# Residual Gelu MLP with shared and per-batch expert output columns

A Trainium2 kernel in raw Bass, and a series of changes to it. Each change is traced through the code, then its result is given.

For each of 16 batches the kernel computes a hidden layer of 2048 units in 16 tiles, applies Gelu, and accumulates 384 shared and 128 expert output columns, to which biases and the input are added. Every fp32 operand is split into a float32r high part, written by Scalar, and a low part, subtracted by Vector, and each product is three matmuls. Sync loads `w` through the four-slot ring `w_raw` during batch 0, and loads the expert that `idx` names and the input for each batch. PE runs `layer1` for tile m into one of four `h_ps` banks and `layer2` for tile m - 2 into the four `out_ps` banks. Counting semaphores such as `w_lo_done`, `h_lo_done`, `layer2_done` and `e_loaded` order the engines, and each engine runs its own instruction stream.

## The reference

~~~python
import numpy as np
import jax
import jax.numpy as jnp
def _softmax(x, axis=-1):
    return jax.nn.softmax(x, axis=axis)
def _gelu(x):
    return jax.nn.gelu(x, approximate=True)
def _silu(x):
    return jax.nn.silu(x)
def _sigmoid(x):
    return jax.nn.sigmoid(x)
def _layernorm(x, axis=-1, eps=1e-05):
    m = jnp.mean(x, axis=axis, keepdims=True)
    v = jnp.var(x, axis=axis, keepdims=True)
    return (x - m) / jnp.sqrt(v + eps)
def _scatter_add(tgt, idx, src, axis=0):
    return tgt.at[idx].add(src)
def _segment_sum(src, seg, n):
    return jax.ops.segment_sum(src, seg, n)
kernel_name = 'mk_cond_resid_d1_seqx_r2_4b7b71'
def setup_inputs(seed: int=0):
    np.random.seed(seed)
    _w = jnp.asarray
    def _rec_inputs():
        import jax
        import jax.numpy as jnp
        _rk = jax.random.key(seed)
        x = -0.000125 + 0.9999 * jax.random.normal(jax.random.fold_in(_rk, 1), (16, 512, 512), jnp.float32)
        _lenS = 512 - jax.random.randint(jax.random.fold_in(_rk, 7), (16,), 0, max(1, 512 // 4) + 1, jnp.int32)
        _lenS2 = 512 - jax.random.randint(jax.random.fold_in(_rk, 8), (16,), 0, max(1, 512 // 4) + 1, jnp.int32)
        itok_B_0_7 = jax.random.randint(jax.random.fold_in(_rk, 11), (16,), 0, 8, jnp.int32)
        return (x, itok_B_0_7)
    x, itok_B_0_7 = _rec_inputs()
    def _L0_cond_setup():
        import jax, jax.numpy as jnp
        import numpy as np
        IN, HID, OUT, PART, E = (512, 2048, 512, 128, 8)
        B, N = (16, 1024)
        key = jax.random.key(seed)
        ks = jax.random.split(key, 8)
        s1 = 1.0 / np.sqrt(IN)
        s2 = 1.0 / np.sqrt(HID)
        return {'x': jax.random.normal(ks[0], (B, N, IN), dtype=jnp.float32), 'indices': jax.random.randint(ks[1], (B,), 0, E, dtype=jnp.int64), 'W1': jax.random.uniform(ks[2], (IN, HID), jnp.float32, -s1, s1), 'b1': jax.random.uniform(ks[3], (HID,), jnp.float32, -s1, s1), 'W2': jax.random.uniform(ks[4], (HID, OUT - PART), jnp.float32, -s2, s2), 'b2': jax.random.uniform(ks[5], (OUT - PART,), jnp.float32, -s2, s2), 'We': jax.random.uniform(ks[6], (E, HID, PART), jnp.float32, -s2, s2), 'be': jax.random.uniform(ks[7], (E, PART), jnp.float32, -s2, s2)}
    _L0_cond_all = _L0_cond_setup()
    _L0_cond_in = {k: v for k, v in _L0_cond_all.items() if k in ('W1', 'b1', 'W2', 'b2', 'We', 'be')}
    del _L0_cond_all
    return {'x': x, 'itok_B_0_7': itok_B_0_7, 'L0_cond_W1': _L0_cond_in['W1'], 'L0_cond_b1': _L0_cond_in['b1'], 'L0_cond_W2': _L0_cond_in['W2'], 'L0_cond_b2': _L0_cond_in['b2'], 'L0_cond_We': _L0_cond_in['We'], 'L0_cond_be': _L0_cond_in['be']}
def reference(x, itok_B_0_7, L0_cond_W1, L0_cond_b1, L0_cond_W2, L0_cond_b2, L0_cond_We, L0_cond_be):
    import jax
    import jax.numpy as jnp
    def _L0_cond_ref(x, indices, W1, b1, W2, b2, We, be):
        import jax, jax.numpy as jnp
        import numpy as np
        IN, HID, OUT, PART, E = (512, 2048, 512, 128, 8)
        B, N = (16, 1024)
        h = jax.nn.gelu(jnp.einsum('bni,ih->bnh', x, W1) + b1, approximate=False)
        shared_x = jnp.einsum('bnh,ho->bno', h, W2) + b2
        We_sel = We[indices]
        be_sel = be[indices]
        expert_x = jnp.einsum('bnh,bhp->bnp', h, We_sel) + be_sel[:, None, :]
        return jnp.concatenate([shared_x, expert_x], axis=-1)
    x = x + _L0_cond_ref(x, itok_B_0_7, L0_cond_W1, L0_cond_b1, L0_cond_W2, L0_cond_b2, L0_cond_We, L0_cond_be)
    return x
_drawn_inputs = setup_inputs
def setup_inputs(seed=0):
    import zlib
    import numpy as np
    out = dict(_drawn_inputs(seed))
    spreads = {}
    factors = {'L0_cond_b1': 6.363, 'L0_cond_b2': 4.872, 'L0_cond_be': 8.0}
    for name, (base, spread) in spreads.items():
        noise = np.random.default_rng([zlib.crc32(name.encode()), seed]).standard_normal(out[name].shape)
        drawn = base * np.exp(spread * noise) if base else spread * noise
        out[name] = jnp.asarray(drawn.astype(out[name].dtype))
    for name, factor in factors.items():
        out[name] = (out[name] * factor).astype(out[name].dtype)
    return out
~~~

## The kernel

This version passes the check below.

~~~python
from contextlib import ExitStack
import concourse.bass as bass
from concourse import mybir
P = 128
B, N, IN, HID, OUT = 16, 512, 512, 2048, 512
PART, E = 128, 8
SHARED = OUT - PART
KC = IN // P
HT = HID // P
OT = OUT // P
ST = SHARED // P
WCOLS = IN + SHARED
W_RING = 4
H_BANKS = 4
HF_RING = 2
H_RING = 3
LAG = 2
EG = 4
GT = HT // EG
EARLY_W = W_RING + LAG + GT
F32 = mybir.dt.float32
F32R = mybir.dt.float32r
I32 = mybir.dt.int32
ALU = mybir.AluOpType
ACT = mybir.ActivationFunctionType
def build(nc, x, idx, w, we, b1, b2, be, out):
    with ExitStack() as ctx:
        def sb(name, shape, dt):
            return ctx.enter_context(nc.sbuf_tensor(name, shape, dt))
        def sem(name):
            return ctx.enter_context(nc.semaphore(name))
        w_hi = sb("w_hi", [P, HT, WCOLS], F32R)
        w_lo = sb("w_lo", [P, HT, WCOLS], F32R)
        e_hi = sb("e_hi", [P, EG, GT * PART], F32R)
        e_lo = sb("e_lo", [P, EG, GT * PART], F32R)
        w_raw = sb("w_raw", [P, W_RING, WCOLS], F32)
        e_raw = sb("e_raw", [P, EG, GT * PART], F32)
        x_raw = sb("x_raw", [P, 2, KC, N], F32)
        x_hi = sb("x_hi", [P, KC, N], F32R)
        x_lo = sb("x_lo", [P, KC, N], F32R)
        h_f32 = sb("h_f32", [P, HF_RING, N], F32)
        h_hi = sb("h_hi", [P, H_RING, N], F32R)
        h_lo = sb("h_lo", [P, H_RING, N], F32R)
        out_sb = sb("out_sb", [P, OT, N], F32)
        b1_sb = sb("b1_sb", [P, HT], F32)
        b2_sb = sb("b2_sb", [P, ST], F32)
        be_sb = sb("be_sb", [P, 2], F32)
        h_ps = ctx.enter_context(nc.psum_tensor("h_ps", [P, H_BANKS, N], F32))
        out_ps = ctx.enter_context(nc.psum_tensor("out_ps", [P, OT, N], F32))
        first_x_loaded = [sem(f"first_x_loaded{k}") for k in range(KC)]
        x_loaded = [sem("x_loaded_even"), sem("x_loaded_odd")]
        w_loaded = [sem(f"w_loaded{r}") for r in range(W_RING)]
        e_loaded = sem("e_loaded")
        biases_loaded = sem("biases_loaded")
        out_stored = [sem(f"out_stored{o}") for o in range(OT)]
        x_hi_done = sem("x_hi_done")
        x_lo_done = sem("x_lo_done")
        w_hi_done = sem("w_hi_done")
        w_lo_done = sem("w_lo_done")
        e_hi_done = sem("e_hi_done")
        e_lo_done = sem("e_lo_done")
        h_hi_done = sem("h_hi_done")
        h_lo_done = sem("h_lo_done")
        layer1_done = sem("layer1_done")
        layer2_done = sem("layer2_done")
        out_summed = sem("out_summed")
        out_ready = sem("out_ready")
        block = ctx.enter_context(nc.Block())
        def x_full(b, par):
            return 8 * b + 8 * par
        @block.sync
        def _(sp):
            def load_w(m):
                if m >= W_RING:
                    sp.wait_ge(w_lo_done, m - W_RING + 1)
                sp.dma_start(w_raw[:, m % W_RING, :], w[m]).then_inc(w_loaded[m % W_RING], 16)
            def load_x(b, par):
                sp.dma_start(x_raw[:, par], x[bass.ds(b, 1)].rearrange("a p k n -> (a p) k n")).then_inc(x_loaded[par], 16)
            def expert_of(b):
                return sp.value_load(idx[0:1, bass.ds(b, 1)], min_val=0, max_val=E - 1)
            def load_expert(e, par):
                sp.dma_start(e_raw[:, :, :],
                             we[bass.ds(e, 1)].rearrange("a p (g n) -> (a p) g n", g=EG)).then_inc(e_loaded, 16)
                sp.dma_start(be_sb[:, par:par + 1],
                             be[bass.ds(e, 1)].rearrange("a p n -> (a p) n")).then_inc(e_loaded, 16)
            def store(b):
                for o in range(OT):
                    sp.wait_ge(out_ready, OT * b + o + 1)
                    sp.dma_start(out[bass.ds(b, 1), o].rearrange("a p n -> (a p) n"),
                                 out_sb[:, o, :]).then_inc(out_stored[o], 16)
            sp.dma_start(x_raw[:, 0, 0], x[0, :, 0]).then_inc(first_x_loaded[0], 16)
            load_w(0)
            for k in range(1, KC):
                sp.dma_start(x_raw[:, 0, k], x[0, :, k]).then_inc(first_x_loaded[k], 16)
            sp.dma_start(b1_sb[:, :], b1).then_inc(biases_loaded, 16)
            load_w(1)
            load_expert(expert_of(0), 0)
            for m in range(2, W_RING):
                load_w(m)
            sp.dma_start(b2_sb[:, :], b2).then_inc(biases_loaded, 16)
            for m in range(W_RING, EARLY_W):
                load_w(m)
            e = expert_of(1)
            sp.wait_ge(e_lo_done, EG)
            load_expert(e, 1)
            for m in range(EARLY_W, HT):
                load_w(m)
            load_x(1, 1)
            store(0)
            with sp.Fori(0, B // 2 - 1) as pair:
                for par in (1, 0):
                    b = 2 * pair + 2 - par
                    sp.wait_ge(out_ready, OT * b)
                    load_x(b + 1, 1 - par)
                    e = expert_of(b + 1)
                    sp.wait_ge(e_lo_done, EG * b + EG)
                    load_expert(e, 1 - par)
                    store(b)
            store(B - 1)
            for o in range(OT):
                sp.wait_ge(out_stored[o], 16 * B)
        @block.scalar
        def _(act):
            def x_split(b, par, k):
                if isinstance(b, int) and b == 0:
                    act.wait_ge(first_x_loaded[k], 16)
                elif k == 0:
                    act.wait_ge(x_loaded[par], x_full(b, par))
                    act.wait_ge(layer1_done, HT * b)
                nc.scalar.activation(x_hi[:, k], x_raw[:, par, k], ACT.Copy).then_inc(x_hi_done, 1)
            def w_split(m):
                act.wait_ge(w_loaded[m % W_RING], 16 * (m // W_RING + 1))
                nc.scalar.activation(w_hi[:, m], w_raw[:, m % W_RING], ACT.Copy).then_inc(w_hi_done, 1)
            def e_split(b, g, first=False):
                act.wait_ge(e_loaded, 32 * b + 32)
                if not first:
                    if g < EG - 1:
                        act.wait_ge(layer2_done, (HT - 1) * (b - 1) + GT * (g + 1))
                    else:
                        act.wait_ge(out_summed, OT * b)
                nc.scalar.activation(e_hi[:, g], e_raw[:, g], ACT.Copy).then_inc(e_hi_done, 1)
            def gelu(b, m):
                act.wait_ge(layer1_done, HT * b + m + 1)
                if m >= HF_RING:
                    act.wait_ge(h_lo_done, HT * b + m - HF_RING + 1)
                if m >= H_RING:
                    act.wait_ge(layer2_done, (HT - 1) * b + m - H_RING + 1)
                bank, bias = h_ps[:, m % H_BANKS], b1_sb[:, m:m + 1]
                nc.scalar.activation(h_f32[:, m % HF_RING], bank, ACT.Gelu, bias=bias)
                nc.scalar.activation(h_hi[:, m % H_RING], bank, ACT.Gelu, bias=bias).then_inc(h_hi_done, 1)
            def batch(b, par, first=False, last=False):
                for m in range(HT):
                    gelu(b, m)
                    if first and m + LAG + 1 < HT:
                        w_split(m + LAG + 1)
                    if first and m in (1, 2):
                        e_split(b, m, first=True)
                    if m == 3:
                        e_split(b, EG - 1, first=first)
                    if m > 3 and m % GT == 3 and not last:
                        e_split(b + 1, m // GT - 1)
                if not last:
                    for k in range(KC):
                        x_split(b + 1, 1 - par, k)
            x_split(0, 0, 0)
            w_split(0)
            for k in range(1, KC):
                x_split(0, 0, k)
            w_split(1)
            e_split(0, 0, first=True)
            w_split(2)
            act.wait_ge(biases_loaded, 32)
            batch(0, 0, first=True)
            with act.Fori(0, B // 2 - 1) as pair:
                batch(2 * pair + 1, 1)
                batch(2 * pair + 2, 0)
            batch(B - 1, 1, last=True)
        @block.vector
        def _(dve):
            def x_split(b, par, k):
                dve.wait_ge(x_hi_done, KC * b + k + 1)
                nc.vector.tensor_tensor(x_lo[:, k], x_raw[:, par, k], x_hi[:, k].bitcast(F32),
                                        ALU.subtract).then_inc(x_lo_done, 1)
            def w_split(m):
                dve.wait_ge(w_hi_done, m + 1)
                nc.vector.tensor_tensor(w_lo[:, m], w_raw[:, m % W_RING], w_hi[:, m].bitcast(F32),
                                        ALU.subtract).then_inc(w_lo_done, 1)
            def e_split(b, g):
                dve.wait_ge(e_hi_done, EG * b + g + 1)
                nc.vector.tensor_tensor(e_lo[:, g], e_raw[:, g], e_hi[:, g].bitcast(F32),
                                        ALU.subtract).then_inc(e_lo_done, 1)
            def h_split(b, m):
                dve.wait_ge(h_hi_done, HT * b + m + 1)
                nc.vector.tensor_tensor(h_lo[:, m % H_RING], h_f32[:, m % HF_RING],
                                        h_hi[:, m % H_RING].bitcast(F32), ALU.subtract).then_inc(h_lo_done, 1)
            def finish(b, par, first=False):
                for o in range(OT):
                    dve.wait_ge(out_summed, OT * b + o + 1)
                    if not first:
                        dve.wait_ge(out_stored[o], 16 * b)
                    bias = b2_sb[:, o:o + 1] if o < ST else be_sb[:, par:par + 1]
                    nc.vector.scalar_tensor_tensor(out_sb[:, o], out_ps[:, o], bias, x_raw[:, par, o],
                                                   ALU.add, ALU.add).then_inc(out_ready, 1)
            def batch(b, par, first=False, last=False):
                for m in range(HT):
                    h_split(b, m)
                    if first and m + LAG + 1 < HT:
                        w_split(m + LAG + 1)
                    if first and m in (1, 2):
                        e_split(b, m)
                    if m == 3:
                        e_split(b, EG - 1)
                    if m > 3 and m % GT == 3 and not last:
                        e_split(b + 1, m // GT - 1)
                if not last:
                    for k in range(KC):
                        x_split(b + 1, 1 - par, k)
                finish(b, par, first)
            x_split(0, 0, 0)
            w_split(0)
            for k in range(1, KC):
                x_split(0, 0, k)
            w_split(1)
            e_split(0, 0)
            w_split(2)
            dve.wait_ge(biases_loaded, 32)
            batch(0, 0, first=True)
            with dve.Fori(0, B // 2 - 1) as pair:
                batch(2 * pair + 1, 1)
                batch(2 * pair + 2, 0)
            batch(B - 1, 1, last=True)
        @block.tensor
        def _(pe):
            def product(ps, hi, lo, v_hi, v_lo, start, stop):
                nc.tensor.matmul(ps, hi, v_hi, start=start, stop=False)
                nc.tensor.matmul(ps, hi, v_lo, start=False, stop=False)
                return nc.tensor.matmul(ps, lo, v_hi, start=False, stop=stop)
            def layer1(b, m, first):
                if first:
                    pe.wait_ge(w_lo_done, m + 1)
                if m >= H_BANKS:
                    pe.wait_ge(h_hi_done, HT * b + m - H_BANKS + 1)
                for k in range(KC):
                    if m == 0:
                        pe.wait_ge(x_lo_done, KC * b + k + 1)
                    c = slice(k * P, (k + 1) * P)
                    last = product(h_ps[:, m % H_BANKS], w_hi[:, m, c], w_lo[:, m, c],
                                   x_hi[:, k], x_lo[:, k], k == 0, k == KC - 1)
                last.then_inc(layer1_done, 1)
            def layer2(m, o):
                if o < ST:
                    hi, lo, c = w_hi[:, m], w_lo[:, m], slice(IN + o * P, IN + (o + 1) * P)
                else:
                    hi, lo, c = e_hi[:, m // GT], e_lo[:, m // GT], slice(m % GT * PART, (m % GT + 1) * PART)
                return product(out_ps[:, o], hi[:, c], lo[:, c], h_hi[:, m % H_RING], h_lo[:, m % H_RING],
                               m == 0, m == HT - 1)
            def layer2_inputs(b, m):
                pe.wait_ge(h_lo_done, HT * b + m + 1)
                if m % GT == 0:
                    pe.wait_ge(e_lo_done, EG * b + m // GT + 1)
            def batch(b, first=False):
                for m in range(HT):
                    layer1(b, m, first)
                    if m < LAG:
                        continue
                    layer2_inputs(b, m - LAG)
                    for o in range(OT):
                        if m == LAG and not first:
                            pe.wait_ge(out_ready, OT * (b - 1) + o + 1)
                        last = layer2(m - LAG, o)
                    last.then_inc(layer2_done, 1)
                layer2_inputs(b, HT - 2)
                for o in range(OT):
                    last = layer2(HT - 2, o)
                    if o == OT - 1:
                        last.then_inc(layer2_done, 1)
                    if o == 0:
                        layer2_inputs(b, HT - 1)
                    layer2(HT - 1, o).then_inc(out_summed, 1)
            batch(0, first=True)
            with pe.Fori(1, B) as b:
                batch(b)
def kernel(x, itok_B_0_7, L0_cond_W1, L0_cond_b1, L0_cond_W2, L0_cond_b2, L0_cond_We, L0_cond_be):
    import numpy as np
    import concourse.bacc as bacc
    from concourse.bass_utils import run_bass_kernel_spmd
    def rows(a, n):
        return np.asarray(a).reshape(n, P, -1)
    w1 = rows(L0_cond_W1, KC).reshape(KC, P, HT, P).transpose(2, 1, 0, 3).reshape(HT, P, IN)
    w2 = rows(L0_cond_W2, HT)
    arrays = {
        "x": np.asarray(x).reshape(B, N, KC, P).transpose(0, 3, 2, 1),
        "idx": np.asarray(itok_B_0_7).reshape(1, B),
        "w": np.concatenate([w1, w2], axis=2),
        "we": np.asarray(L0_cond_We).reshape(E, HT, P, PART).transpose(0, 2, 1, 3).reshape(E, P, HID),
        "b1": np.asarray(L0_cond_b1).reshape(HT, P).T,
        "b2": np.asarray(L0_cond_b2).reshape(ST, P).T,
        "be": np.asarray(L0_cond_be).reshape(E, P, 1),
    }
    arrays = {f"{k}_dram": np.ascontiguousarray(a) for k, a in arrays.items()}
    nc = bacc.Bacc("TRN2", target_bir_lowering=False, num_devices=1)
    args = [nc.dram_tensor(k, a.shape, mybir.dt.from_np(a.dtype), kind="ExternalInput").ap()
            for k, a in arrays.items()]
    out = nc.dram_tensor("out_dram", (B, OT, P, N), F32, kind="ExternalOutput").ap()
    build(nc, *args, out)
    got = run_bass_kernel_spmd(nc, [arrays], core_ids=[0]).results[0]["out_dram"]
    return got.transpose(0, 3, 1, 2).reshape(B, N, OUT)
~~~

## The check

Each version is built for the chip and then run in the instruction-level simulator with its race detector on. The run must end, and the outputs must be finite and agree with the reference within bounds. A version can fail by a data race (a PSUM bank conflict among them), a semaphore race, a deadlock, NaN or inf, wrong values, a read of memory that it has not written, or a refusal by the build. The simulator fills memory that was never written with NaN and refuses most reads of bytes that still belong to an earlier tile.

## Change 1, to the kernel above

~~~diff
--- before.py
+++ after.py
@@ -53,6 +53,7 @@
         e_loaded = sem("e_loaded")
         biases_loaded = sem("biases_loaded")
         out_stored = [sem(f"out_stored{o}") for o in range(OT)]
+        warm_zeroed = sem("warm_zeroed")
         x_hi_done = sem("x_hi_done")
         x_lo_done = sem("x_lo_done")
         w_hi_done = sem("w_hi_done")
@@ -72,7 +73,7 @@
         def _(sp):
             def load_w(m):
                 if m >= W_RING:
-                    sp.wait_ge(w_lo_done, m - W_RING + 1)
+                    sp.wait_ge(w_lo_done, m - W_RING + 2)
                 sp.dma_start(w_raw[:, m % W_RING, :], w[m]).then_inc(w_loaded[m % W_RING], 16)
             def load_x(b, par):
                 sp.dma_start(x_raw[:, par], x[bass.ds(b, 1)].rearrange("a p k n -> (a p) k n")).then_inc(x_loaded[par], 16)
~~~

The change declares a semaphore `warm_zeroed` and raises by one the `w_lo_done` count that `load_w` waits for before it refills a slot of `w_raw`. Two things are to be checked: whether each raised count is reached by splits that do not depend on the load being held, and whether it covers the last read of the slot being refilled.

For m from 4 to 15, `load_w(m)` now waits for `w_lo_done` at m - 2, the count that Vector's `w_split(m - 3)` brings. For m = 4, 5 and 6 these are tiles 1, 2 and 3, loaded without a wait. Beyond them, tile m - 3 is loaded earlier on sync and split in Vector's step m - 6, three steps before tile m is split. The last load ahead of `load_expert(e, 1)` is `load_w(9)`, which needs 7 from step 3, while `e_split(1, 0)` needs that expert only in step 7. The highest count is 13, of 16 raises. No raised count depends on the load it holds.

Slot `m % W_RING` last held tile m - 4. Vector's subtract of it waits for `w_hi_done` at m - 3, so Scalar's copy has read the slot by then, and the subtract is raise number m - 3 of `w_lo_done`. The Trainium skill, "PSUM — Partial Sum Buffer", gives Vector a strict FIFO queue, so m - 2 raises include that one. The slot is free when it is refilled.

Verdict: it passes the check.

Result: the version passed the check.

## Change 2, on top of change 1

~~~diff
--- before.py
+++ after.py
@@ -15,12 +15,13 @@
 HF_RING = 2
 H_RING = 3
 LAG = 2
+WARM = 10
 EG = 4
 GT = HT // EG
 EARLY_W = W_RING + LAG + GT
 F32 = mybir.dt.float32
 F32R = mybir.dt.float32r
-I32 = mybir.dt.int32
+BF16 = mybir.dt.bfloat16
 ALU = mybir.AluOpType
 ACT = mybir.ActivationFunctionType
 def build(nc, x, idx, w, we, b1, b2, be, out):
@@ -45,11 +46,14 @@
         b1_sb = sb("b1_sb", [P, HT], F32)
         b2_sb = sb("b2_sb", [P, ST], F32)
         be_sb = sb("be_sb", [P, 2], F32)
+        warm = sb("warm", [P, N], BF16)
+        gelu_warm = sb("gelu_warm", [P, 1], F32)
         h_ps = ctx.enter_context(nc.psum_tensor("h_ps", [P, H_BANKS, N], F32))
         out_ps = ctx.enter_context(nc.psum_tensor("out_ps", [P, OT, N], F32))
         first_x_loaded = [sem(f"first_x_loaded{k}") for k in range(KC)]
         x_loaded = [sem("x_loaded_even"), sem("x_loaded_odd")]
         w_loaded = [sem(f"w_loaded{r}") for r in range(W_RING)]
+        first_w2_loaded = sem("first_w2_loaded")
         e_loaded = sem("e_loaded")
         biases_loaded = sem("biases_loaded")
         out_stored = [sem(f"out_stored{o}") for o in range(OT)]
@@ -90,10 +94,11 @@
                     sp.dma_start(out[bass.ds(b, 1), o].rearrange("a p n -> (a p) n"),
                                  out_sb[:, o, :]).then_inc(out_stored[o], 16)
             sp.dma_start(x_raw[:, 0, 0], x[0, :, 0]).then_inc(first_x_loaded[0], 16)
-            load_w(0)
+            sp.dma_start(w_raw[:, 0, :IN], w[0, :, :IN]).then_inc(w_loaded[0], 16)
             for k in range(1, KC):
                 sp.dma_start(x_raw[:, 0, k], x[0, :, k]).then_inc(first_x_loaded[k], 16)
             sp.dma_start(b1_sb[:, :], b1).then_inc(biases_loaded, 16)
+            sp.dma_start(w_raw[:, 0, IN:], w[0, :, IN:]).then_inc(first_w2_loaded, 16)
             load_w(1)
             load_expert(expert_of(0), 0)
             for m in range(2, W_RING):
@@ -129,9 +134,12 @@
                     act.wait_ge(x_loaded[par], x_full(b, par))
                     act.wait_ge(layer1_done, HT * b)
                 nc.scalar.activation(x_hi[:, k], x_raw[:, par, k], ACT.Copy).then_inc(x_hi_done, 1)
-            def w_split(m):
-                act.wait_ge(w_loaded[m % W_RING], 16 * (m // W_RING + 1))
-                nc.scalar.activation(w_hi[:, m], w_raw[:, m % W_RING], ACT.Copy).then_inc(w_hi_done, 1)
+            def w_split(m, c=slice(0, WCOLS)):
+                if c.start:
+                    act.wait_ge(first_w2_loaded, 16)
+                else:
+                    act.wait_ge(w_loaded[m % W_RING], 16 * (m // W_RING + 1))
+                nc.scalar.activation(w_hi[:, m, c], w_raw[:, m % W_RING, c], ACT.Copy).then_inc(w_hi_done, 1)
             def e_split(b, g, first=False):
                 act.wait_ge(e_loaded, 32 * b + 32)
                 if not first:
@@ -163,10 +171,13 @@
                 if not last:
                     for k in range(KC):
                         x_split(b + 1, 1 - par, k)
+            act.wait_ge(warm_zeroed, 1)
+            nc.scalar.activation(gelu_warm[:, :], warm[:, 0:1], ACT.Gelu)
             x_split(0, 0, 0)
-            w_split(0)
+            w_split(0, slice(0, IN))
             for k in range(1, KC):
                 x_split(0, 0, k)
+            w_split(0, slice(IN, WCOLS))
             w_split(1)
             e_split(0, 0, first=True)
             w_split(2)
@@ -182,9 +193,9 @@
                 dve.wait_ge(x_hi_done, KC * b + k + 1)
                 nc.vector.tensor_tensor(x_lo[:, k], x_raw[:, par, k], x_hi[:, k].bitcast(F32),
                                         ALU.subtract).then_inc(x_lo_done, 1)
-            def w_split(m):
-                dve.wait_ge(w_hi_done, m + 1)
-                nc.vector.tensor_tensor(w_lo[:, m], w_raw[:, m % W_RING], w_hi[:, m].bitcast(F32),
+            def w_split(m, c=slice(0, WCOLS)):
+                dve.wait_ge(w_hi_done, 1 if c.stop == IN else m + 2)
+                nc.vector.tensor_tensor(w_lo[:, m, c], w_raw[:, m % W_RING, c], w_hi[:, m, c].bitcast(F32),
                                         ALU.subtract).then_inc(w_lo_done, 1)
             def e_split(b, g):
                 dve.wait_ge(e_hi_done, EG * b + g + 1)
@@ -217,10 +228,12 @@
                     for k in range(KC):
                         x_split(b + 1, 1 - par, k)
                 finish(b, par, first)
+            nc.vector.memset(warm[:, :], 0.0).then_inc(warm_zeroed, 1)
             x_split(0, 0, 0)
-            w_split(0)
+            w_split(0, slice(0, IN))
             for k in range(1, KC):
                 x_split(0, 0, k)
+            w_split(0, slice(IN, WCOLS))
             w_split(1)
             e_split(0, 0)
             w_split(2)
@@ -238,7 +251,7 @@
                 return nc.tensor.matmul(ps, lo, v_hi, start=False, stop=stop)
             def layer1(b, m, first):
                 if first:
-                    pe.wait_ge(w_lo_done, m + 1)
+                    pe.wait_ge(w_lo_done, m + 2 if m else 1)
                 if m >= H_BANKS:
                     pe.wait_ge(h_hi_done, HT * b + m - H_BANKS + 1)
                 for k in range(KC):
@@ -271,13 +284,18 @@
                         last = layer2(m - LAG, o)
                     last.then_inc(layer2_done, 1)
                 layer2_inputs(b, HT - 2)
-                for o in range(OT):
-                    last = layer2(HT - 2, o)
-                    if o == OT - 1:
-                        last.then_inc(layer2_done, 1)
-                    if o == 0:
+                for o in range(OT + LAG):
+                    if o < OT:
+                        last = layer2(HT - 2, o)
+                        if o == OT - 1:
+                            last.then_inc(layer2_done, 1)
+                    if o == LAG:
                         layer2_inputs(b, HT - 1)
-                    layer2(HT - 1, o).then_inc(out_summed, 1)
+                    if o >= LAG:
+                        layer2(HT - 1, o - LAG).then_inc(out_summed, 1)
+            pe.wait_ge(warm_zeroed, 1)
+            for _ in range(WARM):
+                nc.tensor.matmul(h_ps[:, H_BANKS - 1], warm[:, :P], warm[:, :], start=True, stop=True)
             batch(0, first=True)
             with pe.Fori(1, B) as b:
                 batch(b)
~~~

The change loads and splits tile 0 of `w` in two pieces, adds warm-up matmuls and a warm-up Gelu on a zeroed `warm`, and staggers the last `layer2` products. Two things are to be checked: whether the warm-up matmuls leave nothing in `h_ps[:, H_BANKS - 1]` that `layer1` would add to, and whether each `w_hi_done` and `w_lo_done` count covers the pieces its waiter needs.

Each `h_ps` slot is 512 fp32, one 2 KiB bank. The ten warm-up matmuls write products of the zeroed `warm` to bank 3, after waiting for the memset's `warm_zeroed`. `layer1(0, 3)` follows on PE, and its `k == 0` product has `start=True`. By the Trainium skill, "PSUM — Partial Sum Buffer", the first matmul of a group clears the bank's written bits and overwrites. `gelu(0, 3)` reads the bank at `layer1_done` 4, so nothing of the warm-up survives.

Scalar splits tile 0's `slice(0, IN)`, its `slice(IN, WCOLS)`, then tiles 1, 2 and on, so `w_hi_done` reads 1, 2, and m + 2 for tile m. Vector keeps that order and waits for 1 and m + 2. `layer1(0, 0)` needs only the first piece, count 1. `layer2(0, o)` follows `layer1(0, 2)`, which waited for 4, beyond the second piece's 2. `load_w(m)` waits for m - 2, the count of tile m - 4, and for m = 4 that is both pieces.

In the staggered tail `layer2(14, o)` is issued in iteration o and `layer2(15, o)` in iteration o + 2, so each sum closes in order.

Verdict: it passes the check.

Result: the version passed the check.

## Change 3, on top of change 2

~~~diff
--- before.py
+++ after.py
@@ -24,6 +24,10 @@
 BF16 = mybir.dt.bfloat16
 ALU = mybir.AluOpType
 ACT = mybir.ActivationFunctionType
+def w_count(m, c=slice(0, WCOLS)):
+    if m == 0:
+        return 1 if c.stop == IN else 3
+    return 2 if m == 1 else m + 2
 def build(nc, x, idx, w, we, b1, b2, be, out):
     with ExitStack() as ctx:
         def sb(name, shape, dt):
@@ -54,6 +58,7 @@
         x_loaded = [sem("x_loaded_even"), sem("x_loaded_odd")]
         w_loaded = [sem(f"w_loaded{r}") for r in range(W_RING)]
         first_w2_loaded = sem("first_w2_loaded")
+        first_e_loaded = sem("first_e_loaded")
         e_loaded = sem("e_loaded")
         biases_loaded = sem("biases_loaded")
         out_stored = [sem(f"out_stored{o}") for o in range(OT)]
@@ -77,15 +82,15 @@
         def _(sp):
             def load_w(m):
                 if m >= W_RING:
-                    sp.wait_ge(w_lo_done, m - W_RING + 2)
+                    sp.wait_ge(w_lo_done, w_count(m - W_RING))
                 sp.dma_start(w_raw[:, m % W_RING, :], w[m]).then_inc(w_loaded[m % W_RING], 16)
             def load_x(b, par):
                 sp.dma_start(x_raw[:, par], x[bass.ds(b, 1)].rearrange("a p k n -> (a p) k n")).then_inc(x_loaded[par], 16)
             def expert_of(b):
                 return sp.value_load(idx[0:1, bass.ds(b, 1)], min_val=0, max_val=E - 1)
-            def load_expert(e, par):
-                sp.dma_start(e_raw[:, :, :],
-                             we[bass.ds(e, 1)].rearrange("a p (g n) -> (a p) g n", g=EG)).then_inc(e_loaded, 16)
+            def load_expert(e, par, g0=0):
+                groups = we[bass.ds(e, 1)].rearrange("a p (g n) -> (a p) g n", g=EG)
+                sp.dma_start(e_raw[:, g0:], groups[:, g0:]).then_inc(e_loaded, 16)
                 sp.dma_start(be_sb[:, par:par + 1],
                              be[bass.ds(e, 1)].rearrange("a p n -> (a p) n")).then_inc(e_loaded, 16)
             def store(b):
@@ -98,10 +103,15 @@
             for k in range(1, KC):
                 sp.dma_start(x_raw[:, 0, k], x[0, :, k]).then_inc(first_x_loaded[k], 16)
             sp.dma_start(b1_sb[:, :], b1).then_inc(biases_loaded, 16)
+            load_w(1)
             sp.dma_start(w_raw[:, 0, IN:], w[0, :, IN:]).then_inc(first_w2_loaded, 16)
-            load_w(1)
-            load_expert(expert_of(0), 0)
-            for m in range(2, W_RING):
+            load_w(2)
+            e = expert_of(0)
+            sp.dma_start(e_raw[:, 0], we[bass.ds(e, 1), :, :GT * PART].rearrange("a p n -> (a p) n")
+                         ).then_inc(first_e_loaded, 16)
+            load_w(3)
+            load_expert(e, 0, 1)
+            for m in range(4, W_RING):
                 load_w(m)
             sp.dma_start(b2_sb[:, :], b2).then_inc(biases_loaded, 16)
             for m in range(W_RING, EARLY_W):
@@ -177,10 +187,10 @@
             w_split(0, slice(0, IN))
             for k in range(1, KC):
                 x_split(0, 0, k)
+            w_split(1)
             w_split(0, slice(IN, WCOLS))
-            w_split(1)
+            w_split(2)
             e_split(0, 0, first=True)
-            w_split(2)
             act.wait_ge(biases_loaded, 32)
             batch(0, 0, first=True)
             with act.Fori(0, B // 2 - 1) as pair:
@@ -194,7 +204,7 @@
                 nc.vector.tensor_tensor(x_lo[:, k], x_raw[:, par, k], x_hi[:, k].bitcast(F32),
                                         ALU.subtract).then_inc(x_lo_done, 1)
             def w_split(m, c=slice(0, WCOLS)):
-                dve.wait_ge(w_hi_done, 1 if c.stop == IN else m + 2)
+                dve.wait_ge(w_hi_done, w_count(m, c))
                 nc.vector.tensor_tensor(w_lo[:, m, c], w_raw[:, m % W_RING, c], w_hi[:, m, c].bitcast(F32),
                                         ALU.subtract).then_inc(w_lo_done, 1)
             def e_split(b, g):
@@ -233,10 +243,10 @@
             w_split(0, slice(0, IN))
             for k in range(1, KC):
                 x_split(0, 0, k)
+            w_split(1)
             w_split(0, slice(IN, WCOLS))
-            w_split(1)
+            w_split(2)
             e_split(0, 0)
-            w_split(2)
             dve.wait_ge(biases_loaded, 32)
             batch(0, 0, first=True)
             with dve.Fori(0, B // 2 - 1) as pair:
@@ -251,7 +261,7 @@
                 return nc.tensor.matmul(ps, lo, v_hi, start=False, stop=stop)
             def layer1(b, m, first):
                 if first:
-                    pe.wait_ge(w_lo_done, m + 2 if m else 1)
+                    pe.wait_ge(w_lo_done, w_count(m, slice(0, IN)) if m == 0 else w_count(m))
                 if m >= H_BANKS:
                     pe.wait_ge(h_hi_done, HT * b + m - H_BANKS + 1)
                 for k in range(KC):
~~~

The change reorders the startup loads and splits of `w`, takes the split counts from `w_count`, and loads group 0 of the first expert in a DMA that raises `first_e_loaded`. Two things are to be checked: whether `w_count` matches the order in which the splits raise `w_hi_done` and `w_lo_done`, and whether the wait in `e_split(0, 0)` covers the load of `e_raw[:, 0]`.

Scalar and Vector split tile 0's `slice(0, IN)`, tile 1, tile 0's `slice(IN, WCOLS)`, tile 2, then tiles 3 to 15. The counts run 1, 2, 3, 4 and then m + 2, the values of `w_count`. `load_w(4)` waits for 3, past both pieces of tile 0, and `layer2(0, o)` follows `layer1(0, 2)`, which waited for 4. The counts match the order.

Scalar's `e_split(0, 0, first=True)` waits for `e_loaded` at 32, while the DMA into `e_raw[:, 0]` raises `first_e_loaded`. The 32 come from the two DMAs of `load_expert(e, 0, 1)`, issued later on sync. All three have 128 partitions as slowest dim on both sides, so by the Trainium skill, "DMA: Bandwidth & Descriptors", each uses all 16 engines. There each engine consumes its ring in order, and its semaphore increment is a strongly ordered write that lands only after every earlier write from that engine. A full 32 includes such an increment from all 16 engines, each after that engine's share of `e_raw[:, 0]`. Group 0 has landed when Scalar reads it.

Verdict: it passes the check.

Result: the version passed the check.
